# A change to a kernel

A Trainium2 kernel in raw Bass. Each change is traced through the code before it is run; then its result is given, and at the end why.

## The inputs

From the reference program:

~~~python
kernel_name = 'mk_audio_tower_d1_tok_audfeat256_r4_011a84'
~~~

The reference program's inputs, by name, type and shape:

~~~text
x: float32 [8, 375, 64]
L0_tok_l_in_w: float32 [192, 64]
L0_tok_l_in_b: float32 [192]
L0_tok_l_out_w: float32 [64, 64]
L0_tok_l_out_b: float32 [64]
L0_tok_ln1_g: float32 [64]
L0_tok_ln1_b: float32 [64]
L0_tok_ff_w1: float32 [256, 64]
L0_tok_ff_b1: float32 [256]
L0_tok_ff_w2: float32 [64, 256]
L0_tok_ff_b2: float32 [64]
L0_tok_ln2_g: float32 [64]
L0_tok_ln2_b: float32 [64]
L0_tok_m_in_w: float32 [192, 64]
L0_tok_m_in_b: float32 [192]
L0_tok_m_out_w: float32 [64, 64]
L0_tok_m_out_b: float32 [64]
L0_attn_W_Q: float32 [64, 64]
L0_attn_W_K: float32 [64, 64]
L0_attn_W_V: float32 [64, 64]
L0_ffn_Wq_pk: float32 [64, 512]
L0_ffn_pk_keys: float32 [2, 64, 8, 32]
L0_ffn_Wq: float32 [64, 512]
L0_ffn_keys_table: float32 [32768, 64]
L0_ffn_values_table: float32 [32768, 64]
L0_ffn_Wo: float32 [512, 64]
~~~

## The kernel

This version passes the check below. Parts that the changes do not touch are left out, as marked.

~~~python
from contextlib import ExitStack
import concourse.bass as bass
from concourse import mybir
import numpy as np
ALU = mybir.AluOpType
ACT = mybir.ActivationFunctionType
AX = mybir.AxisListType
F32 = mybir.dt.float32
F32R = mybir.dt.float32r
F16 = mybir.dt.float16
BF16 = mybir.dt.bfloat16
B, L, D = 8, 375, 64
NPAIR = B // 2
KSIZE = 32
LOUT = L - KSIZE + 1
NF = L // 2 + 1
S = NF + 1
XCH = 3
XROWS = L // XCH
H = 8
DH = D // H
QT = ((0, 95), (95, 94))
EPS = 1e-5
TT = ((0, 128), (128, 128), (256, 88))
NT = len(TT)
DFF = 4 * D
NKEY = 64
TOPK = 16
DKEY = 32
NCH = NKEY * NKEY // 128
NCAND = 100
NEG = -3.0e38
FAR = -30000.0
DELTA = 5e-7
CONST = {}
# ... lines 36 to 40 left out
NCONST = _at
WT = {}
# ... lines 43 to 47 left out
NWT = _at
BIAS = {n: i for i, n in enumerate(("bq1", "bk1", "bv1", "bo1", "g1", "b1", "fb1a", "fb1b", "fb2", "g2", "b2",
                                    "bq2", "bk2", "bv2", "bo2"))}
NBIAS = len(BIAS)
def audio_tower(nc, consts, xrows, xcols, weights, biases, pkw, wq, wo, tables, out):
    with ExitStack() as ctx:
        def sb(name, shape, dt=F32):
            return ctx.enter_context(nc.sbuf_tensor(name, shape, dt))
        ps = ctx.enter_context(nc.psum_tensor("ps", [128, 8, 512], F32))
# ... lines 57 to 62 left out
        def const(name):
            return cst[:, CONST[name][0]:CONST[name][1]]
        def weight(name):
            return wts[:, WT[name][0]:WT[name][1]]
        def bias(name):
            return bia[:, BIAS[name]:BIAS[name] + 1]
        token_mixer(nc, ps, hT, const, weight, bias, epst, cst, wts, bia, consts, xrows, xcols, weights, biases)
        retention(nc, ps, hT, x2T, epst, const, weight)
        product_key_attention(nc, ps, hT, x2T, const, pkw, wq, wo, tables, out)
def token_mixer(nc, ps, hT, const, weight, bias, epst, cst, wts, bia, consts, xrows, xcols, weights, biases):
    with ExitStack() as ctx:
        def sb(name, shape, dt=F32):
            return ctx.enter_context(nc.sbuf_tensor(name, shape, dt))
        def sem(name):
            return ctx.enter_context(nc.semaphore(name))
# ... lines 78 to 90 left out
        P = sb("P", [95, 4, 4, S])
        Z = sb("Z", [95, 4, 4])
        rz = sb("rz", [95, 4, 4])
        PT = sb("PT", [95, 2, 2, 4 * 95])
# ... lines 95 to 128 left out
        AHEAD = {pt0_ready: 1, pt1_ready: 1, pv_done: 1, oT_ready: 2}
        two = [slice(0, 2), slice(2, 4)]
        def bank2(b, width=S):
            return ps[:, b, 0:2 * width].rearrange("p (a s) -> p a s", a=2)
        with nc.Block() as block:
            @block.sync
            def _(sp_):
# ... lines 136 to 141 left out
                sp_.dma_start(cst[:, d1:s0], consts[:, d1:s0]).then_inc(s_const, 16)
                sp_.dma_start(wts[:, :], weights).then_inc(s_w, 16)
                sp_.dma_start(bia[:, :], biases).then_inc(s_w, 16)
                sp_.dma_start(cst[:, s0:NCONST], consts[:, s0:NCONST]).then_inc(s_sel, 16)
# ... lines 146 to 151 left out
                def feed_keys(par, p):
                    k = kT[:, p, :] if isinstance(p, int) else kT[:, bass.ds(p, 1), :].rearrange("p a s -> p (a s)")
                    nc.gpsimd.tensor_copy(kp[:, par, :], k).then_inc(kp_ready, 1)
                def feed_values(par, p):
                    for kt, (k0, kn) in enumerate(QT):
                        blocks = vz[0:kn, par, kt, :].rearrange("p (h x) -> p h x", h=H)
                        for b2 in range(2):
                            c0 = 64 * b2
                            v = vt[0:kn, kt, 128 * p + c0:128 * p + c0 + 64] if isinstance(p, int) else \
                                vt[0:kn, kt, bass.ds(p * 128 + c0, 64)]
                            nc.gpsimd.tensor_copy(blocks[:, :, c0:c0 + DH], v.rearrange("p (h d) -> p h d", h=H)).then_inc(vz_ready, 1)
# ... lines 163 to 184 left out
                def layer_norm(k, x, ready, n_ready, n):
                    for g in range(2):
                        pe.wait_ge(ready, n_ready + g)
                        nc.tensor.matmul(ps[:, g, 0:2 * S], const("mean"), x[:, two[g], :], start=True, stop=True).then_inc(mean_mm, 1)
                    for g in range(2):
                        pe.wait_ge(sqr_done, 2 * k + g + 1)
                        nc.tensor.matmul(ps[:, 2 + g, 0:2 * S], const("mean"), sqr[:, two[g], :], start=True, stop=True).then_inc(var_mm, 1)
# ... lines 192 to 212 left out
                def scores(par, t):
                    qt, b2, hf = t // 4, (t // 2) % 2, t % 2
                    q0, n = QT[qt]
                    for j in range(4):
                        mm = nc.tensor.matmul(ps[0:n, 2 * hf + j // 2, (j % 2) * S:(j % 2 + 1) * S],
                                              qz[:, par, b2, 4 * hf + j, q0:q0 + n], kp[:, par, :], start=True, stop=True)
                    mm.then_inc(score_done, 1)
                def turn_probabilities(k, t):
                    hf, n = t % 2, QT[t // 4][1]
                    pe.wait_ge(pn_ready, k + 1)
                    pe.wait_ge(pt0_ready, k + 1)
                    pe.wait_ge(pt1_ready, k + 1)
                    for j in range(4):
                        for kt, (k0, kn) in enumerate(QT):
                            mm = nc.tensor.transpose(ps[0:kn, 4 + kt, 95 * j:95 * j + n],
                                                     P[0:n, t % 4, j, k0:k0 + kn], const("eye")[0:n, 0:n])
                    mm.then_inc(ptr_done, 1)
# ... lines 230 to 319 left out
                def deviations(k):
                    for g in range(2):
                        act.wait_ge(cen_done, 2 * k + g + 1)
                        nc.scalar.activation(sqr[:, two[g], :], cen[:, two[g], :], ACT.Square).then_inc(sqr_done, 1)
                    for g in range(2):
                        act.wait_ge(var_mm, 2 * k + g + 1)
                        nc.scalar.activation(rstd[:, two[g], :], bank2(2 + g), ACT.Ln, bias=epst[:, :]).then_inc(log_done, 1)
                    for g in range(2):
                        act.wait_ge(log_done, 2 * k + g + 1)
                        nc.scalar.activation(rstd[:, two[g], :], rstd[:, two[g], :], ACT.Exp, scale=-0.5).then_inc(rstd_done, 1)
# ... lines 330 to 340 left out
                def exponentials(t):
                    hf, n = t % 2, QT[t // 4][1]
                    for j in range(4):
                        a = nc.scalar.activation(P[0:n, t % 4, j, :], ps[0:n, 2 * hf + j // 2, (j % 2) * S:(j % 2 + 1) * S],
                                                 ACT.Exp, bias=ebias[0:n, hf, j:j + 1], scale=DH ** -0.5,
                                                 accum_out=Z[0:n, t % 4, j:j + 1])
                    a.then_inc(exp_done, 1)
# ... lines 348 to 351 left out
                    def copy_turned(t):
                        act.wait_ge(ptr_done, 8 * p + t + 1)
                        nc.scalar.activation(PT[:, t % 2, 1, :], ps[0:95, 5, 0:380], ACT.Copy).then_inc(pt1_ready, 1)
                    def copy_output(qt):
                        q0, m = QT[qt]
                        act.wait_ge(pv_done, 8 * p + (4 * qt + 4) + 1)
                        nc.scalar.activation(oT[:, bass.ds(p, 1), q0:q0 + m].rearrange("p a s -> p (a s)"),
                                             ps[:, 6 + qt, 0:m], ACT.Identity, bias=bias("bv1")).then_inc(oT_ready, 1)
# ... lines 360 to 391 left out
            def _(dve):
                V = nc.vector
                def layer_norm(k, gain, shift):
                    for g in range(2):
                        dve.wait_ge(mean_mm, 2 * k + g + 1)
                        V.tensor_tensor(cen[:, two[g], :], x1[:, two[g], :], bank2(g), ALU.subtract).then_inc(cen_done, 1)
                    for g in range(2):
                        dve.wait_ge(rstd_done, 2 * k + g + 1)
                        V.scalar_tensor_tensor(sqr[:, two[g], :], cen[:, two[g], :], gain, rstd[:, two[g], :], ALU.mult, ALU.mult).then_inc(norm_done, 1)
                        dve.wait_ge(norm_done, 2 * k + g + 1)
                        V.tensor_scalar(x1[:, two[g], :], sqr[:, two[g], :], shift, None, ALU.add).then_inc(ln_done, 1)
# ... lines 403 to 416 left out
                def row_max(k, t):
                    hf, n = t % 2, QT[t // 4][1]
                    dve.wait_ge(score_done, k + 1)
                    V.tensor_reduce(negmax[0:n, hf, :].rearrange("p (b h) -> p b h", b=2),
                                    ps[0:n, 2 * hf:2 * hf + 2, 0:2 * S].rearrange("p b (h k) -> p b h k", h=2),
                                    AX.X, ALU.max, negate=True).then_inc(max_done, 1)
                    dve.wait_ge(max_done, k + 1)
                    V.tensor_scalar(ebias[0:n, hf, :], negmax[0:n, hf, :], DH ** -0.5, None, ALU.mult).then_inc(ebias_done, 1)
                def mask_queries(par, p, b2):
                    q = qT[:, p:p + 1, :] if isinstance(p, int) else qT[:, bass.ds(p, 1), :]
                    V.tensor_tensor(qz[:, par, b2, :, :], q.to_broadcast([128, H, S]),
                                    const("batch_head")[:, H * b2:H * b2 + H, None].to_broadcast([128, H, S]), ALU.mult).then_inc(qz_ready, 1)
# ... lines 429 to 436 left out
                        def copy_turned(t):
                            dve.wait_ge(ptr_done, 8 * p + t + 1)
                            V.tensor_copy(PT[:, t % 2, 0, :], ps[0:95, 4, 0:380]).then_inc(pt0_ready, 1)
# ... lines 440 to 516 left out
def retention(nc, ps, hT, x2T, epst, const, weight):
    with ExitStack() as ctx:
        def sb(name, shape, dt=F32):
            return ctx.enter_context(nc.sbuf_tensor(name, shape, dt))
        def sem(name):
            return ctx.enter_context(nc.semaphore(name))
# ... lines 523 to 536 left out
        def flat(a):
            return a.rearrange("p a s -> p (a s)")
        with nc.Block() as block:
            @block.tensor
            def _(pe):
                def layer_norm(k, ready, first):
                    for p in range(NPAIR):
                        if ready is not None:
                            pe.wait_ge(ready, first + 2 * p)
                        nc.tensor.matmul(ps[:, p, 0:LOUT], const("mean"), hT[:, p, :], start=True, stop=True).then_inc(mean_mm, 1)
                    for p in range(NPAIR):
                        pe.wait_ge(sqr_done, NPAIR * k + p + 1)
                        nc.tensor.matmul(ps[:, 4 + p, 0:LOUT], const("mean"), sqr[:, p, :], start=True, stop=True).then_inc(var_mm, 1)
# ... lines 550 to 568 left out
                def scores(b):
                    p, rows = b // 2, slice(64 * (b % 2), 64 * (b % 2) + 64)
                    pe.wait_ge(rot_ready, NPAIR + p + 1)
                    if b == 0:
                        pe.wait_ge(v_ready, NT)
                        pe.wait_ge(sin_done, 2 * NPAIR)
                    if b >= 2:
                        pe.wait_ge(dec_ready, NT * (b - 1))
                    for t, (t0, n) in enumerate(TT):
                        nc.tensor.matmul(ps[0:n, 3 * (b % 2) + t, 0:LOUT - t0], rqk[rows, 1, p, t0:t0 + n],
                                         rqk[rows, 0, p, t0:LOUT], start=True, stop=True).then_inc(score_mm, 1)
                def mix(b):
                    p, b2 = b // 2, b % 2
                    pe.wait_ge(dec_ready, NT * (b + 1))
                    if b >= 2:
                        pe.wait_ge(ret_done, b - 1)
                    for t, (t0, n) in enumerate(TT):
                        mm = nc.tensor.matmul(ps[64 * b2:64 * b2 + 64, 6 + b2, t0:LOUT],
                                              rv[0:n, t, 128 * p + 64 * b2:128 * p + 64 * b2 + 64],
                                              dec[0:n, b2, t, 0:LOUT - t0], start=(t == 0), stop=(t == NT - 1))
                    mm.then_inc(ret_mm, 1)
# ... lines 590 to 617 left out
            def _(pool):
                for w in range(2):
                    for p in range(NPAIR):
                        pool.wait_ge(raw_ready, NPAIR * w + p + 1)
                        if w == 1:
                            pool.wait_ge(rot_ready, p + 1)
                        nc.gpsimd.tensor_tensor(rcos[:, p, :], raw[:, w, p, :], const("cos"), ALU.mult).then_inc(cos_done, 1)
            @block.vector
            def _(dve):
                V = nc.vector
                def layer_norm(k):
                    for p in range(NPAIR):
                        dve.wait_ge(mean_mm, NPAIR * k + p + 1)
                        V.tensor_tensor(cen[:, p, :], hT[:, p, :], ps[:, p, 0:LOUT], ALU.subtract).then_inc(cen_done, 1)
                    for p in range(NPAIR):
                        dve.wait_ge(rlog_done, NPAIR * k + p + 1)
                        V.tensor_tensor(x2T[:, p, :], cen[:, p, :], rstd[:, p, :], ALU.mult).then_inc(ln_done, 1)
# ... lines 635 to 642 left out
                def decay(b):
                    for t, (t0, n) in enumerate(TT):
                        dve.wait_ge(score_mm, NT * b + t + 1)
                        if b >= 2:
                            dve.wait_ge(ret_mm, b - 1)
                        V.tensor_tensor(dec[0:n, b % 2, t, 0:LOUT - t0], ps[0:n, 3 * (b % 2) + t, 0:LOUT - t0],
                                        const("decay")[0:n, 0:LOUT - t0], ALU.mult).then_inc(dec_ready, 1)
                def add(b):
                    rows = slice(64 * (b % 2), 64 * (b % 2) + 64)
                    dve.wait_ge(ret_mm, b + 1)
                    V.tensor_tensor(hT[rows, b // 2, :], hT[rows, b // 2, :], ps[rows, 6 + b % 2, 0:LOUT], ALU.add).then_inc(ret_done, 1)
# ... lines 654 to 659 left out
def product_key_attention(nc, ps, hT, x2T, const, pkw, wq, wo, tables, out):
    with ExitStack() as ctx:
        def sb(name, shape, dt=F32):
            return ctx.enter_context(nc.sbuf_tensor("k_" + name, shape, dt))
        def sem(name):
            return ctx.enter_context(nc.semaphore("k_" + name))
        NDC = NCH // 2
        NSPLIT = NDC // 2
        WINDOW = (0, 2, 3, 1)
# ... lines 669 to 690 left out
        MX, AM, LOW, DT, EDT = range(5)
# ... lines 692 to 697 left out
        X = sb("X", [128, 2, 4, LOUT], F16)
        W = sb("W", [128, 8, 2, LOUT])
# ... lines 700 to 705 left out
        P = sb("P", [128, NT, LOUT])
# ... lines 707 to 709 left out
        PT = sb("PT", [128, NT, LOUT])
# ... lines 711 to 718 left out
        a_step, low_step, high_ready, low_ready, x_mm, x_ready = (
            sem("a_step"), sem("low_step"), sem("high_ready"), sem("low_ready"), sem("x_mm"), sem("x_ready"))
        log_mm, e_done, w_done, main_done = sem("log_mm"), sem("e_done"), sem("w_done"), sem("main_done")
        gains_mm, gains_ready, kv_ready, vw_mm, vw_ready, q_mm, qT_ready = (
            sem("gains_mm"), sem("gains_ready"), sem("kv_ready"), sem("vw_mm"), sem("vw_ready"), sem("q_mm"), sem("qT_ready"))
# ... lines 724 to 727 left out
        AHEAD = {q_mm: 1, gain_ready: 1, main_done: 8, y_done: 1}
        def ahead(s):
            return AHEAD[s]
        def wait_alone(eng, s, value):
            eng.wait_ge(s, value)
            eng.sem_inc(passed, 1)
        def score_area(t, pj):
            return ((4 + pj, 0), (4 + pj, 128), (MID1, 0))[t]
        def rounds(eng, body):
            with eng.Fori(0, H // 2) as hh:
                for slot in range(2):
                    body.head(hh, slot)
                    with eng.Fori(0, NPAIR) as pair:
                        for par in range(2):
                            g = hh * 8 + pair + 4 * slot
                            i = hh * 16 + pair * 2 + (8 * slot + par)
                            body.item(i, slot, par, g, pair)
        with nc.Block() as block:
            @block.sync
            def _(sync):
                def load(slot, head):
                    if isinstance(head, int):
                        t, q = tables[head], wq[:, head, :]
                    else:
                        t = tables[bass.ds(head, 1)].rearrange("a p c d -> p (a c) d")
                        q = wq[:, bass.ds(head, 1), :].rearrange("p a d -> p (a d)")
                    sync.dma_start(tab[:, slot, :, :], t).then_inc(s_tab[slot], 16)
                    sync.dma_start(wqh[:, slot, :], q).then_inc(s_tab[slot], 16)
                for s, n in AHEAD.items():
                    sync.sem_inc(s, n)
                sync.dma_start(const("dft")[0:DKEY, 0:128 * H], pkw[:, 0:128 * H]).then_inc(s_load, 16)
                sync.dma_start(pkw_sb[:, :, :].rearrange("p a b -> p (a b)"), pkw[:, 128 * H:256 * H]).then_inc(s_load, 16)
                load(0, 0)
                sync.dma_start(wos[:, :, :], wo).then_inc(s_wo, 16)
                load(1, 1)
                with sync.Fori(0, H // 2 - 1) as hh:
                    for slot in range(2):
                        wait_alone(sync, main_done, hh * (16 * NDC) + (8 * NDC * (slot + 1) + ahead(main_done)))
                        wait_alone(sync, q_mm, hh * 16 + (8 * (slot + 1) + ahead(q_mm)))
                        load(slot, hh * 2 + (slot + 2))
                sync.wait_ge(s_tab[0], 32 * (H // 2))
                sync.sem_inc(s_tab[0], 32)
            @block.tensor
            def _(pe):
                mm_, tr_ = nc.tensor.matmul, nc.tensor.transpose
                eye = const("eye")
                def similarities(n, par, head):
                    wait_alone(pe, xs_ready, n + 1)
                    for t, (t0, m) in enumerate(TT):
                        rhs = (wf[:, head, :, :] if isinstance(head, int) else wf[:, bass.ds(head, 1), :, :].rearrange("p a b k -> p (a b) k"))
                        mm = mm_(ps[0:m, MID0, 128 * t:128 * t + 128], xs[:, par, t0:t0 + m], rhs, start=True, stop=True)
                    mm.then_inc(sim_mm, 1)
                def turn_scores(n, r):
                    if r == 0:
                        pe.wait_ge(low_ready, n + 1)
                    else:
                        pe.wait_ge(x_ready, 2 * n + 1)
                    bank = ps[:, MID0, :].bitcast(F16)
                    for k in range(2):
                        for t, (t0, m) in enumerate(TT):
                            mm = tr_(bank[:, LOUT * k + t0:LOUT * k + t0 + m],
                                     spl[0:m, t, 2 * r + k:2 * r + k + 2, :, :].rearrange("p b x j -> p (b x j)"), eye16[0:m, 0:m])
                    mm.then_inc(x_mm, 1)
                def log_weights(i, par, d):
                    for k in range(2):
                        c = 2 * d + k
                        mm = mm_(ps[:, 2 * (d % 2) + k, 0:LOUT], sel[:, (c // 8) % 2, c % 8, :], X[:, par, c // 8, :], start=True, stop=True)
                    mm.then_inc(log_mm, 1)
                def table_sum(i, slot, par, d):
                    sums = ps[:, 4 + par, 0:LOUT]
                    at = 8 * WINDOW[d // 4] + 2 * (d % 4)
                    if d % 2 == 0:
                        pe.wait_ge(w_done, i * NDC + (d + 1))
                        for k in range(2):
                            mm = mm_(sums, tab[:, slot, at + k, :], W[:, d % 8, k, :], start=(d == 0 and k == 0), stop=False)
                    else:
                        pe.wait_ge(high_done, i * NSPLIT + (d // 2 + 1))
                        for k in range(2):
                            for t in (tab_high, tab_low):
                                mm_(sums, t[:, slot, at // 4, k, :], W_high[:, (d // 2) % 2, k, :], start=False, stop=False)
                        pe.wait_ge(low_done, i * NSPLIT + (d // 2 + 1))
                        for k in range(2):
                            mm = mm_(sums, tab_high[:, slot, at // 4, k, :], W_low[:, (d // 2) % 2, k, :], start=False,
                                     stop=(d == NDC - 1 and k == 1))
                    mm.then_inc(main_done, 1)
                def spread_gains(i, pj):
                    pe.wait_ge(y_done, i + ahead(y_done))
                    pe.wait_ge(gain_ready, i + ahead(gain_ready))
                    for t, (t0, m) in enumerate(TT):
                        mm = tr_(ps[:, MID1, t0:t0 + m], gain[0:m, pj, t:t + 1].to_broadcast([m, 128]), eye[0:m, 0:m])
                    mm.then_inc(gains_mm, 1)
                def queries(i, slot, par, pj):
                    wait_alone(pe, kv_ready, i + 1)
                    mm_(ps[64:128, 4 + pj, 0:LOUT], wqh[:, slot, :], xs[:, par, :], start=True, stop=True).then_inc(q_mm, 1)
                def project_values(i, head):
                    wait_alone(pe, kv_ready, i + 1)
                    rhs = wos[:, head, :] if isinstance(head, int) else wos[:, bass.ds(head, 1), :].rearrange("p a d -> p (a d)")
                    for t, (t0, m) in enumerate(TT):
                        mm = mm_(ps[0:m, MID1, 64 * t:64 * t + 64], kv[0:64, t0:t0 + m], rhs, start=True, stop=True)
                    mm.then_inc(vw_mm, 1)
                def attention_scores(i, pj, last=False):
                    if not last:
                        pe.wait_ge(qT_ready, i + 1)
                    wait_alone(pe, vw_ready, i + 1)
                    for t, (t0, m) in enumerate(TT):
                        keys = t0 + m
                        bank, c0 = score_area(t, pj)
                        mm_(ps[0:m, bank, c0:c0 + keys], qT[64:128, pj, t0:t0 + m], kv[64:128, 0:keys], start=True, stop=False)
                        mm = mm_(ps[0:m, bank, c0 + t0:c0 + keys], eyeb[0:m, 0:m], causb[0:m, 0:m], start=False, stop=True)
                    mm.then_inc(s_mm, 1)
                def turn_probabilities(i, pj):
                    pe.wait_ge(p_done, i + 1)
                    for kt, (k0, kn) in enumerate(TT):
                        bank, c0 = ((MID1, 0), (4 + pj, 0), (MID1, LOUT))[kt]
                        for t, (t0, m) in enumerate(TT):
                            if t >= kt:
                                mm = tr_(ps[0:kn, bank, c0 + t0 - k0:c0 + t0 - k0 + m], P[0:m, t, k0:k0 + kn], eye[0:m, 0:m])
                    mm.then_inc(pt_mm, 1)
                def attention_output(i):
                    pe.wait_ge(pt_ready, i + 1)
                    pe.wait_ge(pt1_ready, i + 1)
                    for t, (t0, m) in enumerate(TT):
                        for kt, (k0, kn) in enumerate(TT[:t + 1]):
                            mm = mm_(ps[0:m, MID1, 64 * t:64 * t + 64], PT[0:kn, kt, t0 - k0:t0 - k0 + m], vw[0:kn, kt, :],
                                     start=(kt == 0), stop=(kt == t))
                    mm.then_inc(y_mm, 1)
                pe.wait_ge(s_load, 32)
                for p in range(2):
                    mm = mm_(ps[0:64, p, 0:64], (pkw0, pkw_sb)[p][:, 0, 0:64], (pkw0, pkw_sb)[p][:, 0, 64:128], start=True, stop=True)
                mm.then_inc(wf_mm, 1)
                pe.wait_ge(wf_ready, 2)
                similarities(0, 0, 0)
                for p in range(2):
                    for h in range(1, H):
                        mm = mm_(ps[0:64, 2 + p, 64 * h:64 * h + 64], (pkw0, pkw_sb)[p][:, h, 0:64], (pkw0, pkw_sb)[p][:, h, 64:128], start=True, stop=True)
                    mm.then_inc(wf_mm, 1)
                pe.wait_ge(wf_ready, 3)
                for t, (t0, m) in enumerate(TT):
                    for p in range(NPAIR):
                        mm = tr_(ps[0:m, (0, 1, 4)[t], 128 * p:128 * p + 128], hT[:, p, t0:t0 + m], eye)
                    mm.then_inc(y_mm0, 1)
                pe.wait_ge(cast_done, 4)
                pe.wait_ge(zeroed, 6)
                pe.wait_ge(wf_ready, 4)
                turn_scores(0, 0)
                turn_scores(0, 1)
                pe.wait_ge(y_ready0, NT)
                log_weights(0, 0, 0)
                log_weights(0, 0, 1)
                for d in range(2):
                    pe.wait_ge(e_done, d + 1)
                    log_weights(0, 0, d + 2)
                pe.wait_ge(x_ready, 2)
                similarities(1, 1, 0)
                pe.wait_ge(s_wo, 16)
                class Body:
                    @staticmethod
                    def head(hh, slot):
                        wait_alone(pe, s_tab[slot], hh * 32 + 32)
                        wait_alone(pe, tab_low_ready, hh * 16 + (8 * slot + 8))
                    @staticmethod
                    def item(i, slot, par, g, pair):
                        nj = 1 - par
                        for d in range(NDC):
                            pe.wait_ge(e_done, i * NDC + (d + 3))
                            if d + 4 < NDC:
                                log_weights(i, par, d + 4)
                            else:
                                if d == NDC - 4:
                                    pe.wait_ge(x_ready, i * 2 + 3)
                                log_weights(i + 1, nj, d + 4 - NDC)
                            table_sum(i, slot, par, d)
                            if d == 0:
                                spread_gains(i, nj)
                            if d == 3:
                                queries(i, slot, par, nj)
                                project_values(i, g // 4 if par else ((g + 31) // 4) % 8)
                            if d == 6:
                                attention_scores(i, nj)
                            if d == 9:
                                turn_scores(i + 1, 0)
                            if d == 10:
                                turn_probabilities(i, nj)
                            if d == 12:
                                turn_scores(i + 1, 1)
                                attention_output(i)
                            if d == 14:
                                pe.wait_ge(x_ready, i * 2 + 4)
                                similarities(i + 2, par, (g + 1) // 4)
                rounds(pe, Body)
                n = H * B
                spread_gains(n, 1)
                project_values(n, H - 1)
                attention_scores(n, 1, last=True)
                turn_probabilities(n, 1)
                attention_output(n)
            @block.scalar
            def _(act):
                A = nc.scalar.activation
                def copy_similarities(n):
                    act.wait_ge(sim_mm, n + 1)
                    A(sS[:, 0:2, :, :], ps[:, MID0, 0:256], ACT.Copy)
                    A(sS[0:88, 2, :, :], ps[0:88, MID0, 256:384], ACT.Copy).then_inc(sim_ready, 1)
                def candidate_weights(n):
                    act.wait_ge(thr_ready, n * 6 + 6)
                    A(ecs[:, :, :], rc[:, :, :], ACT.Exp)
                    A(small[:, EDT, :], small[:, DT, :], ACT.Exp).then_inc(ecs_ready, 1)
                def high_part(n):
                    act.wait_ge(a_step, n * 3 + 3)
                    A(spl[:, :, 0:4, 0, :], aS[:, :, :, :, :].rearrange("p t u a j -> p t (u a) j"), ACT.Copy).then_inc(high_ready, 1)
                def copy_turned(n, par, r):
                    act.wait_ge(x_mm, n * 2 + (r + 1))
                    A(X[:, par, 2 * r:2 * r + 2, :], ps[:, MID0, :].bitcast(F16)[:, 0:2 * LOUT], ACT.Copy).then_inc(x_ready, 1)
                def exponentials(i, d):
                    act.wait_ge(main_done, i * NDC + (d - 7 + ahead(main_done)))
                    act.wait_ge(log_mm, i * NDC + (d + 1))
                    A(W[:, d % 8, :, :], ps[:, 2 * (d % 2):2 * (d % 2) + 2, 0:LOUT], ACT.Exp).then_inc(e_done, 1)
                def weights_high(i, d):
                    act.wait_ge(main_done, i * NDC + (d - 3 + ahead(main_done)))
                    act.wait_ge(w_done, i * NDC + (d + 1))
                    A(W_high[:, (d // 2) % 2, :, :], W[:, d % 8, :, :], ACT.Copy).then_inc(high_done, 1)
                def table_high(slot, loads, part):
                    act.wait_ge(s_tab[slot], loads * 32)
                    if isinstance(part, int):
                        o, rows = tab_high[:, slot, part, :, :], tab[:, slot, 4 * part + 2:4 * part + 4, :]
                    else:
                        o = tab_high[:, slot, bass.ds(part, 1), :, :].rearrange("p a k x -> p (a k) x")
                        rows = tab[:, slot, bass.ds(part * 4 + 2, 2), :]
                    A(o, rows, ACT.Copy).then_inc(tab_high_ready, 1)
                def copy_gains(i):
                    act.wait_ge(gains_mm, i + 1)
                    A(gains[:, :], ps[:, MID1, 0:LOUT], ACT.Copy).then_inc(gains_ready, 1)
                def copy_projected_values(i):
                    act.wait_ge(vw_mm, i + 1)
                    A(vw[:, 0:2, :], ps[:, MID1, 0:128], ACT.Copy)
                    A(vw[0:88, 2, :], ps[0:88, MID1, 128:192], ACT.Copy).then_inc(vw_ready, 1)
                def copy_queries(i, par, pj):
                    act.wait_ge(q_mm, i + (1 + ahead(q_mm)))
                    A(qT[64:128, par, :], ps[64:128, 4 + pj, 0:LOUT], ACT.Copy, scale=D ** -0.5).then_inc(qT_ready, 1)
                def probabilities(i, pj):
                    act.wait_ge(nmax_done, i * 3 + 3)
                    for t, (t0, m) in enumerate(TT):
                        bank, c0 = score_area(t, pj)
                        a = A(P[0:m, t, 0:t0 + m], ps[0:m, bank, c0:c0 + t0 + m], ACT.Exp, bias=nmax[0:m, t:t + 1],
                              accum_out=zz[0:m, t:t + 1])
                    a.then_inc(p_done, 1)
                def copy_turned_probabilities(i):
                    act.wait_ge(pt_mm, i + 1)
                    A(PT[:, 0, :], ps[:, MID1, 0:LOUT], ACT.Copy)
                    A(PT[0:88, 2, 0:88], ps[0:88, MID1, LOUT:LOUT + 88], ACT.Copy).then_inc(pt_ready, 1)
                act.wait_ge(wf_mm, 1)
                A(wf[:, 0, :, :], ps[0:64, 0:2, 0:64], ACT.Copy).then_inc(wf_ready, 1)
                act.wait_ge(zeroed, 6)
                copy_similarities(0)
                for p in range(2):
                    act.wait_ge(wf_mm, p + 2)
                    A(wf[:, 1:H, p, :], ps[0:64, 2 + p, 64:512].rearrange("p (h k) -> p h k", h=H - 1), ACT.Copy).then_inc(wf_ready, 1)
                for t, (t0, m) in enumerate(TT):
                    act.wait_ge(y_mm0, t + 1)
                    A(y[0:m, :, t, :], ps[0:m, (0, 1, 4)[t], :].rearrange("p (b d) -> p b d", b=B), ACT.Copy).then_inc(y_ready0, 1)
                candidate_weights(0)
                for part in range(8):
                    table_high(0, 1, part)
                high_part(0)
                copy_turned(0, 0, 0)
                exponentials(0, 0)
                class Body:
                    @staticmethod
                    def head(hh, slot):
                        pass
                    @staticmethod
                    def item(i, slot, par, g, pair):
                        nj = 1 - par
                        for d in range(NDC):
                            if d + 1 < NDC:
                                exponentials(i, d + 1)
                            else:
                                exponentials(i + 1, 0)
                            if d == 0:
                                copy_turned(i, par, 1)
                            if d == 2:
                                copy_similarities(i + 1)
                            if d == 4:
                                copy_gains(i)
                            if d == 7:
                                copy_queries(i, par, nj)
                                copy_projected_values(i)
                            if d == 9:
                                table_high(1 - slot, i // 16 + (1 + slot), pair * 2 + par)
                            if d == 10:
                                candidate_weights(i + 1)
                                high_part(i + 1)
                            if d == 11:
                                probabilities(i, nj)
                            if d == 13:
                                copy_turned(i + 1, nj, 0)
                            if d == 14:
                                copy_turned_probabilities(i)
                            if d % 2 == 1:
                                weights_high(i, d)
                rounds(act, Body)
                n = H * B
                exponentials(n, 1)
                copy_turned(n, 0, 1)
                copy_gains(n)
                copy_projected_values(n)
                probabilities(n, 1)
                copy_turned_probabilities(n)
                act.wait_ge(y_done, n + 1 + ahead(y_done))
                for t, (t0, m) in enumerate(TT):
                    act.dma_start(out[:, t0:t0 + m, :].rearrange("b t d -> t b d"), y[0:m, :, t, :]).then_inc(s_out, 16)
                act.wait_ge(s_out, 16 * NT)
            @block.gpsimd
            def _(pool):
                G = nc.gpsimd
                def centre_scores(n):
                    pool.wait_ge(thr_ready, n * 6 + 6)
                    for a in range(2):
                        G.tensor_tensor(aS[:, :, :, a, :], sS[:, :, a, :].rearrange("p t (u j) -> p t u j", u=2),
                                        off[:, :, a, None, None].to_broadcast([128, NT, 2, 32]), ALU.subtract).then_inc(a_step, 1)
                def low_part(n):
                    pool.wait_ge(high_ready, n + 1)
                    G.tensor_tensor(spl[:, :, 0:4, 1, :], aS[:, :, :, :, :].rearrange("p t u a j -> p t (u a) j"),
                                    spl[:, :, 0:4, 0, :], ALU.subtract).then_inc(low_step, 1)
                def weights_low(i, d):
                    pool.wait_ge(high_done, i * NSPLIT + (d // 2 + 1))
                    G.tensor_tensor(W_low[:, (d // 2) % 2, :, :], W[:, d % 8, :, :], W_high[:, (d // 2) % 2, :, :].bitcast(F32),
                                    ALU.subtract).then_inc(low_done, 1)
                def table_low(slot, head, part):
                    pool.wait_ge(tab_high_ready, head * 8 + (part + 1))
                    o, high = (a[:, slot, bass.ds(part, 1), :, :].rearrange("p a k x -> p (a k) x") for a in (tab_low, tab_high))
                    G.tensor_tensor(o, tab[:, slot, bass.ds(part * 4 + 2, 2), :], high.bitcast(F32), ALU.subtract).then_inc(tab_low_ready, 1)
                pool.wait_ge(zeroed, 6)
                centre_scores(0)
                low_part(0)
                class Body:
                    @staticmethod
                    def head(hh, slot):
                        pass
                    @staticmethod
                    def item(i, slot, par, g, pair):
                        for d in range(NDC):
                            if d % 2 == 1:
                                weights_low(i, d)
                            if d == 7:
                                centre_scores(i + 1)
                            if d == 9:
                                low_part(i + 1)
                            if d == 13:
                                table_low(1 - slot, i // 8 + 1, pair * 2 + par)
                rounds(pool, Body)
            @block.vector
            def _(dve):
                V = nc.vector
                def take_tokens(par, pair):
                    s = x2T[64 * par:64 * par + 64, pair, :] if isinstance(pair, int) else \
                        x2T[64 * par:64 * par + 64, bass.ds(pair, 1), :].rearrange("p a s -> p (a s)")
                    V.tensor_copy(xs[:, par, :], s).then_inc(xs_ready, 1)
                STEPS = 6 + 6 + 6 + 2 + 3 + 3 + 3
                def halves_max(n, second):
                    if second:
                        wait_alone(dve, top_step, n * STEPS + 12)
                    else:
                        wait_alone(dve, sim_ready, n + 1)
                    for t, (t0, m) in enumerate(TT):
                        for p in range(2):
                            o = top[0:m, t, p, 8:16] if second else top[0:m, t, p, 0:8]
                            V.max(o, (rp if second else sS)[0:m, t, p, :]).then_inc(top_step, 1)
                def halves_drop(n):
                    wait_alone(dve, top_step, n * STEPS + 6)
                    for t, (t0, m) in enumerate(TT):
                        for p in range(2):
                            V.match_replace(rp[0:m, t, p, :], top[0:m, t, p, 0:8], sS[0:m, t, p, :], NEG).then_inc(top_step, 1)
                def candidates(n):
                    dve.wait_ge(top_step, n * STEPS + 18)
                    for r, c, lo, hi, k in ((0, 0, 0, 4, 16), (1, 64, 4, 16, 3)):
                        V.tensor_tensor(cand[:, :, c:c + (hi - lo) * k].rearrange("p t (a b) -> p t a b", b=k),
                                        top[:, :, 1, lo:hi, None].to_broadcast([128, NT, hi - lo, k]),
                                        top[:, :, 0, None, 0:k].to_broadcast([128, NT, hi - lo, k]), ALU.add).then_inc(top_step, 1)
                def sums_max(n, second):
                    wait_alone(dve, top_step, n * STEPS + (26 if second else 20))
                    for t in range(NT):
                        o = fin[:, t, 8:16] if second else fin[:, t, 0:8]
                        V.max(o, (rc if second else cand)[:, t, :]).then_inc(top_step, 1)
                def sums_drop(n):
                    wait_alone(dve, top_step, n * STEPS + 23)
                    for t in range(NT):
                        V.match_replace(rc[:, t, :], fin[:, t, 0:8], cand[:, t, :], NEG).then_inc(top_step, 1)
                def threshold(n):
                    dve.wait_ge(top_step, n * STEPS + STEPS)
                    mx = fin[:, :, 0]
                    V.tensor_reduce(small[:, AM, :], top[:, :, :, :].rearrange("p t a k -> p t (a k)"), AX.X, ALU.max,
                                    apply_absolute_value=True).then_inc(thr_ready, 1)
                    V.tensor_tensor(rc[:, :, :], cand[:, :, :], fin[:, :, 0:1].to_broadcast([128, NT, NCAND]), ALU.subtract).then_inc(thr_ready, 1)
                    dve.wait_ge(thr_ready, n * 6 + 1)
                    V.scalar_tensor_tensor(small[:, LOW, :], small[:, AM, :], -DELTA, fin[:, :, 15], ALU.mult, ALU.add).then_inc(thr_ready, 1)
                    dve.wait_ge(thr_ready, n * 6 + 3)
                    V.scalar_tensor_tensor(small[:, MX, :], mx, -80.0, small[:, LOW, :], ALU.add, ALU.max).then_inc(thr_ready, 1)
                    dve.wait_ge(thr_ready, n * 6 + 4)
                    V.tensor_tensor(small[:, DT, :], small[:, MX, :], mx, ALU.subtract)
                    V.tensor_copy(off[:, :, 1], top[:, :, 1, 0]).then_inc(thr_ready, 1)
                    V.tensor_tensor(off[:, :, 0], small[:, MX, :], top[:, :, 1, 0], ALU.subtract).then_inc(thr_ready, 1)
                def clamp_scores(n):
                    dve.wait_ge(a_step, n * 3 + 2)
                    V.tensor_scalar(aS[:, :, :, :, :], aS[:, :, :, :, :], -NEG, FAR, ALU.min, ALU.max).then_inc(a_step, 1)
                def repeat_block(n):
                    dve.wait_ge(low_step, n + 1)
                    V.tensor_copy(spl[:, :, 4, :, :], spl[:, :, 0, :, :]).then_inc(low_ready, 1)
                def softmax_sum(n):
                    dve.wait_ge(ecs_ready, n + 1)
                    for t in range(NT):
                        V.scalar_tensor_tensor(ecs[:, t, :], cand[:, t, :], small[:, MX, t:t + 1], ecs[:, t, :], ALU.is_ge, ALU.mult,
                                               accum_out=zs[:, t:t + 1]).then_inc(z_done, 1)
                def token_gain(n, par):
                    dve.wait_ge(z_done, n * 3 + 3)
                    V.reciprocal(zs[:, :], zs[:, :]).then_inc(rz_z, 1)
                    dve.wait_ge(rz_z, n + 1)
                    V.tensor_tensor(gain[:, par, :], small[:, EDT, :], zs[:, :], ALU.mult).then_inc(gain_ready, 1)
                def weights(i, d):
                    dve.wait_ge(e_done, i * NDC + (d + 1))
                    V.scalar_tensor_tensor(W[:, d % 8, :, :], W[:, d % 8, :, :], 1.0, W[:, d % 8, :, :],
                                           ALU.is_ge, ALU.mult).then_inc(w_done, 1)
                def scale_sums(i, pj):
                    dve.wait_ge(gains_ready, i + 1)
                    dve.wait_ge(main_done, i * NDC + ahead(main_done))
                    V.tensor_tensor(kv[:, :], ps[:, 4 + pj, 0:LOUT], gains[:, :], ALU.mult).then_inc(kv_ready, 1)
                def row_max(i, pj):
                    dve.wait_ge(s_mm, i + 1)
                    for t, (t0, m) in enumerate(TT):
                        bank, c0 = score_area(t, pj)
                        V.tensor_reduce(nmax[0:m, t:t + 1], ps[0:m, bank, c0:c0 + t0 + m], AX.X, ALU.max, negate=True).then_inc(nmax_done, 1)
                def row_sum(i):
                    dve.wait_ge(p_done, i + 1)
                    V.reciprocal(rz[:, :], zz[:, :]).then_inc(rz_ready, 1)
                def copy_turned_probabilities(i, pj):
                    dve.wait_ge(pt_mm, i + 1)
                    V.tensor_copy(PT[:, 1, 0:216], ps[:, 4 + pj, 0:216]).then_inc(pt1_ready, 1)
                def add_output(i, b):
                    dve.wait_ge(y_mm, i + 1)
                    for t, (t0, m) in enumerate(TT):
                        o = y[0:m, b, t, :] if isinstance(b, int) else y[0:m, bass.ds(b, 1), t, :].rearrange("p a d -> p (a d)")
                        a = V.scalar_tensor_tensor(o, ps[0:m, MID1, 64 * t:64 * t + 64], rz[0:m, t:t + 1], o, ALU.mult, ALU.add)
                    a.then_inc(y_done, 1)
                def cast(o, name):
                    V.tensor_copy(o, const(name)).then_inc(cast_done, 1)
                take_tokens(0, 0)
                take_tokens(1, 0)
                V.memset(wf[:, H, :, :], 0.0).then_inc(wf_ready, 1)
                V.memset(ps[:, 5, :], 0.0).then_inc(zeroed, 1)
                V.memset(qT[:, 1, :], 0.0).then_inc(zeroed, 1)
                V.memset(sS[:, 2, :, :], 0.0).then_inc(zeroed, 1)
                V.memset(top[:, 2, :, :], 0.0).then_inc(zeroed, 1)
                V.memset(gain[:, :, :], 0.0).then_inc(zeroed, 1)
                V.memset(zz[:, :], 1.0).then_inc(zeroed, 1)
                cast(sel[:, :, :, :].rearrange("p w c m -> p (w c m)"), "sel")
                cast(eye16[:, :], "eye")
                cast(eyeb[:, :], "eye")
                cast(causb[:, :], "causal")
                dve.wait_ge(zeroed, 6)
                halves_max(0, False)
                halves_drop(0)
                halves_max(0, True)
                candidates(0)
                sums_max(0, False)
                sums_drop(0)
                sums_max(0, True)
                threshold(0)
                clamp_scores(0)
                softmax_sum(0)
                token_gain(0, 0)
                repeat_block(0)
                dve.wait_ge(tab_high_ready, 8)
                for part in range(8):
                    V.tensor_tensor(tab_low[:, 0, part, :, :], tab[:, 0, 4 * part + 2:4 * part + 4, :],
                                    tab_high[:, 0, part, :, :].bitcast(F32), ALU.subtract).then_inc(tab_low_ready, 1)
                class Body:
                    @staticmethod
                    def head(hh, slot):
                        pass
                    @staticmethod
                    def item(i, slot, par, g, pair):
                        nj = 1 - par
                        for d in range(NDC):
                            weights(i, d)
                            if d == 2:
                                halves_max(i + 1, False)
                            if d == 3:
                                halves_drop(i + 1)
                            if d == 4:
                                halves_max(i + 1, True)
                            if d == 5:
                                scale_sums(i, nj)
                                candidates(i + 1)
                            if d == 6:
                                sums_max(i + 1, False)
                                sums_drop(i + 1)
                            if d == 7:
                                sums_max(i + 1, True)
                            if d == 8:
                                threshold(i + 1)
                            if d == 9:
                                clamp_scores(i + 1)
                            if d == 10:
                                row_max(i, nj)
                            if d == 11:
                                repeat_block(i + 1)
                            if d == 12:
                                row_sum(i)
                                softmax_sum(i + 1)
                            if d == 13:
                                token_gain(i + 1, nj)
                                dve.wait_ge(q_mm, i + 1 + ahead(q_mm))
                                take_tokens(par, (pair + 1) % 4)
                            if d == 14:
                                copy_turned_probabilities(i, nj)
                            if d == 15:
                                add_output(i, pair * 2 if par else ((pair + 3) % 4) * 2 + 1)
                rounds(dve, Body)
                n = H * B
                scale_sums(n, 1)
                row_max(n, 1)
                row_sum(n)
                copy_turned_probabilities(n, 1)
                add_output(n, B - 1)
def _constants():
    c = np.zeros((128, NCONST), np.float32)
    def put(name, a):
        lo, hi = CONST[name]
        a = np.asarray(a, np.float64 if a.dtype == np.float64 else np.float32)
        c[:a.shape[0], lo:hi] = a.reshape(a.shape[0], -1)
    l = np.arange(L).reshape(XCH, XROWS)[:, :, None]
    ang = 2.0 * np.pi * ((l * np.arange(NF)[None, None, :]) % L) / L
    put("dft", np.concatenate([np.cos(ang), np.sin(ang)], 2).transpose(1, 0, 2))
    pos = np.arange(S)[:, None].astype(np.float64)
    div = np.exp(np.arange(0, D, 2) * (-np.log(10000.0) / D))
    pe = np.zeros((S, D), np.float32)
    pe[:, 0::2] = np.sin(pos * div)
    pe[:, 1::2] = np.cos(pos * div)
    put("pe", np.concatenate([pe.T, pe.T], 0))
    put("eye", np.eye(128, dtype=np.float32))
    p = np.arange(128)
    put("mean", (p[:, None] // D == p[None, :] // D) / np.float32(D))
    put("batch_head", (p[:, None] // DH == np.arange(2 * H)[None, :]).astype(np.float32))
    rot = np.zeros((128, 128), np.float32)
    rot[p[1::2], p[0::2]] = -1.0
    rot[p[0::2], p[1::2]] = 1.0
    put("rot", rot)
    inv = (np.float32(1.0) / np.float32(10000.0) ** (np.arange(0, D, 2, dtype=np.float32) / np.float32(D))).astype(np.float32)
    angles = np.arange(LOUT, dtype=np.float32)[None, :] * np.repeat(inv, 2)[:, None]
    put("cos", np.tile(np.cos(angles), (2, 1)))
    put("sin", np.tile(np.sin(angles), (2, 1)))
    diff = np.arange(LOUT)[None, :] - p[:, None]
    put("decay", np.where(diff >= 0, np.exp(np.maximum(diff, 0).astype(np.float32) * np.float32(np.log(0.96875))), 0.0).astype(np.float32))
    put("causal", np.where(p[None, :] > p[:, None], -1.0e30, 0.0).astype(np.float32))
    m = np.arange(128)
    sel = np.zeros((128, 2, 8, 128), np.float32)
    for swapped in range(2):
        for c8 in range(8):
            for part in (0, 32):
                sel[64 * swapped + part + m % 32, swapped, c8, m] = 1.0
                sel[64 * (1 - swapped) + part + 4 * c8 + m // 32, swapped, c8, m] = 1.0
    put("sel", sel)
    return c
def _pair(w):
    z = np.zeros((128, 128), w.dtype)
    z[:64, :64] = w
    z[64:, 64:] = w
    return z
def _twice(w):
    return np.concatenate([w, w], 0)
def _arrays(i):
    t = {k[7:]: np.asarray(v) for k, v in i.items() if k.startswith("L0_tok_")}
    x = np.asarray(i["x"])
    a = {}
    a["consts"] = _constants()
    a["xrows"] = x.reshape(B, XCH, XROWS, D).transpose(2, 1, 0, 3)
    a["xcols"] = x.transpose(0, 2, 1).reshape(NPAIR, 128, L).transpose(1, 0, 2)
    li, mi = t["l_in_w"], t["m_in_w"]
    blocks = {
        "q1": _pair(li[:D].T), "k1": _pair(li[D:2 * D].T), "v1": _pair(li[2 * D:].T), "o1": _pair(t["l_out_w"].T),
        "q2": _pair(mi[:D].T), "k2": _pair(mi[D:2 * D].T), "v2": _pair(mi[2 * D:].T), "o2": _pair(t["m_out_w"].T),
        "f1": _twice(t["ff_w1"].T), "f2": t["ff_w2"].T.reshape(2, 128, D).transpose(1, 0, 2).reshape(128, 2 * D),
        "rq": _pair(np.asarray(i["L0_attn_W_Q"])), "rk": _pair(np.asarray(i["L0_attn_W_K"])),
        "rv": _pair(np.asarray(i["L0_attn_W_V"])),
    }
    a["weights"] = np.concatenate([blocks[n] for n in WT], 1)
    lb, mb = t["l_in_b"], t["m_in_b"]
    cols = {
        "bq1": lb[:D], "bk1": lb[D:2 * D], "bv1": lb[2 * D:], "bo1": t["l_out_b"], "g1": t["ln1_g"], "b1": t["ln1_b"],
        "fb1a": t["ff_b1"][:128], "fb1b": t["ff_b1"][128:], "fb2": t["ff_b2"], "g2": t["ln2_g"], "b2": t["ln2_b"],
        "bq2": mb[:D], "bk2": mb[D:2 * D], "bv2": mb[2 * D:], "bo2": t["m_out_b"],
    }
    a["biases"] = np.stack([cols[n] if cols[n].size == 128 else _twice(cols[n]) for n in BIAS], 1)
    wpk = np.asarray(i["L0_ffn_Wq_pk"]).reshape(D, 2, H, DKEY).transpose(3, 1, 2, 0)
    pk = np.asarray(i["L0_ffn_pk_keys"]).transpose(3, 0, 2, 1)
    a["pkw"] = np.concatenate([wpk, pk], 3).reshape(DKEY, 16 * 128)
    a["wq"] = np.asarray(i["L0_ffn_Wq"]).reshape(D, H, D)
    a["wo"] = np.asarray(i["L0_ffn_Wo"]).reshape(H, D, D).transpose(1, 0, 2)
    tab = np.concatenate([np.asarray(i["L0_ffn_values_table"]), np.asarray(i["L0_ffn_keys_table"])], 1)
    tab = tab.reshape(H, 2, 8, 4, 2, 32, 128)
    a["tables"] = tab.transpose(0, 3, 5, 4, 1, 2, 6).reshape(H, 128, NCH, 128)
    return {k: np.ascontiguousarray(v) for k, v in a.items()}
def kernel(**inputs):
    import concourse.bacc as _bacc
    from concourse.bass_utils import run_bass_kernel_spmd as _run
    nc = _bacc.Bacc("TRN2", target_bir_lowering=False, num_devices=1)
    arrays, args = {}, {}
    for name, a in _arrays(inputs).items():
        arrays[f"in_{name}"] = a
        args[name] = nc.dram_tensor(f"in_{name}", a.shape, mybir.dt.from_np(a.dtype), kind="ExternalInput").ap()
    args["out"] = nc.dram_tensor("out_0", (B, LOUT, D), F32, kind="ExternalOutput").ap()
    audio_tower(nc, **args)
    r = _run(nc, [arrays], core_ids=[0])
    return r.results[0]["out_0"]
~~~

## The check

Each version is built for the chip and then run in the instruction-level simulator with its race detector on. The run must end, and the outputs must be finite and agree with the reference within bounds. A version can fail by a data race, a semaphore race, a deadlock, NaN or inf, wrong values, a read of memory that it has not written, or a refusal by the build. The simulator fills memory that was never written with NaN and refuses most reads of bytes that still belong to an earlier tile.

## Change 1, to the kernel above

~~~diff
--- before.py
+++ after.py
@@ -875,7 +875,7 @@
                 log_weights(0, 0, 0)
                 log_weights(0, 0, 1)
                 for d in range(2):
-                    pe.wait_ge(e_done, d + 1)
+                    pe.wait_ge(w_done, d + 1)
                     log_weights(0, 0, d + 2)
                 pe.wait_ge(x_ready, 2)
                 similarities(1, 1, 0)
@@ -889,7 +889,7 @@
                     def item(i, slot, par, g, pair):
                         nj = 1 - par
                         for d in range(NDC):
-                            pe.wait_ge(e_done, i * NDC + (d + 3))
+                            pe.wait_ge(w_done, i * NDC + (d + 3))
                             if d + 4 < NDC:
                                 log_weights(i, par, d + 4)
                             else:
@@ -1145,7 +1145,7 @@
                     V.tensor_tensor(gain[:, par, :], small[:, EDT, :], zs[:, :], ALU.mult).then_inc(gain_ready, 1)
                 def weights(i, d):
                     dve.wait_ge(e_done, i * NDC + (d + 1))
-                    V.scalar_tensor_tensor(W[:, d % 8, :, :], W[:, d % 8, :, :], 1.0, W[:, d % 8, :, :],
+                    V.scalar_tensor_tensor(W[:, d % 8, :, :], ps[:, 2 * (d % 2):2 * (d % 2) + 2, 0:LOUT], 0.0, W[:, d % 8, :, :],
                                            ALU.is_ge, ALU.mult).then_inc(w_done, 1)
                 def scale_sums(i, pj):
                     dve.wait_ge(gains_ready, i + 1)
@@ -1244,6 +1244,8 @@
                                 add_output(i, pair * 2 if par else ((pair + 3) % 4) * 2 + 1)
                 rounds(dve, Body)
                 n = H * B
+                weights(n, 0)
+                weights(n, 1)
                 scale_sums(n, 1)
                 row_max(n, 1)
                 row_sum(n)
~~~

### Trace

1. The hunks, in order.
 - PE prologue: the wait before `log_weights(0, 0, d + 2)` moves from `e_done` to `w_done`, values 1 and 2. It guards banks 0-3.
 - PE `item`: the wait at each d moves from `e_done` to `w_done`, value 16i+d+3.
 - DVE `weights`: in0 becomes `ps[:, 2 * (d % 2):2 * (d % 2) + 2, 0:LOUT]`, the threshold 0.0; in1 and out stay `W[:, d % 8]`.
 - DVE tail: `weights(n, 0)` and `weights(n, 1)` with n=64.

2. Operand legality. in0 is [128,2,344] fp32 in PSUM, in1 and out [128,2,344] in SBUF. The Trainium skill's PSUM page allows VectorE one PSUM tensor input; there is one. Out coincides with in1 element for element. Legal.

3. Does the DVE read see the right log? `weights(i, d)` waits `e_done` at 16i+d+1. ACT's `exponentials` reached that after `log_mm` at 16i+d+1, so PE's write is complete. The next write to that bank pair is `log_weights` for d+2, at PE step d-2, behind `w_done` 16i+(d-2)+3 = 16i+d+1, which is `weights(i, d)` itself. In the prologue, log 2 into banks 0-1 waits `w_done` 1, log 3 into banks 2-3 waits 2. Closed.

4. Did `e_done` also protect ACT's read? Each `w_done` increment follows a DVE wait on the same-numbered `e_done`, so the new wait implies the old one. At the same time ACT may read d+1: the other bank pair. ACT and DVE never meet in one bank. `w_done` has one incrementing engine. Closed.

5. Can the prologue lock? PE waits `w_done` 1 after both `turn_scores`. DVE must finish its prologue: `sim_ready`, `a_step`, `ecs_ready`, `low_step`, `tab_high_ready` 8 come from ACT and Pool work placed before `exponentials(0, 0)`, fed by earlier PE work. `e_done` 1 needs `log_mm` 1, already issued. `weights(0, 1)` needs ACT step 0, `log_mm` 2, issued. PE then continues; `x_ready` 2 comes from ACT step 0 and both `x_mm` are issued. No cycle.

6. Can the loop lock? PE step p now needs DVE steps up to p+1 complete, plus `weights(p+2)`. So a DVE task at step s may depend only on PE steps up to s-2.
 - s=2 `halves_max`: similarities from the previous item's d=14.
 - s=5 `scale_sums`: gains from PE 0, and the previous item's sums.
 - s=9 `clamp_scores`: Pool 7, behind ACT `weights_high(7)` and ACT 7's `q_mm`, `vw_mm` from PE 3; its main_done wait needs table_sum(3).
 - s=10 `row_max`: PE 6.
 - s=11 `repeat_block`: ACT 10, whose `exponentials(11)` needs the log from PE 7.
 - s=12 `row_sum`: ACT 11, log from PE 8.
 - s=14: `pt_mm` from PE 10.
 - s=15 `add_output`: `y_mm` from PE 12.
 All hold. The tightest are s=14 and s=15. PE 14 needs `weights(i+1, 0)`, so s=15, so PE 12; PE 12 needs `pt_ready` and `pt1_ready`, from ACT 14 (log 15, PE 11) and DVE 14. `x_ready` 2i+3 at PE 12 comes from ACT 13, fed by PE 9 and the log of PE 10. Closed.

7. Forward chain of `weights(d)` itself: ACT step d-1 needs log d, issued at PE d-4, which needs `weights(d-2)`. Strictly earlier. Closed.

8. Last item, i=63. PE d=14 waits 1025, d=15 waits 1026. The body gives 1024; the two tail calls supply the rest. `e_done` 1025 comes from ACT 63's step 15, 1026 from `exponentials(n, 1)`; logs come from PE 12 and 13. PE then writes logs 2 and 3 of item 64 after those reads; nobody reads them. W slots 0 and 1 were freed by ACT's `main_done` waits. Without the tail calls PE would hang; they are present and match.

9. Values. Is log >= 0 the same mask as exp(log) >= 1? It differs only where log is a tiny negative number whose exp rounds to 1, about -3e-8. `small[:, LOW, :]` lies DELTA·AM = 5e-7·AM below the sixteenth sum, so selected entries sit above zero by that less the fp16 split error. The low part's subnormal spacing is about 6e-8, so with a very small AM the split error can reach that margin, and if the two masks differ at all, it is at a borderline candidate. The -60000 entries give exp 0 times 0: finite. AM depends on inputs not printed, so a small risk of wrong values remains.

10. Later readers: `weights_high`, `weights_low` and even `table_sum` read W after `w_done`, and W still holds the masked exp.

11. Weighing. The riskiest new access is DVE's read of log banks 0-3 against PE's refill; `pe.wait_ge(w_done, i * NDC + (d + 3))` closes it, and the tail calls close the hang. Left over is the borderline mask at small scores. The forecast is a pass.

Verdict before the run: it passes the check (chance of passing: 88 in 100).

### Result

The version passed the check. It also gave the right result on a Trainium2 chip.

## Why change 1 passed

A near version deadlocked:

~~~text
DeadlockException: Deadlock detected!
simulate(): machine quiescent with 28 timeline(s) still parked — deadlock:
  core 0 I-3105: parked on SemWait { wait: SyncWait { sync_type: semaphore, id: 216, ant_name: Some("k_w_done"), wait_mode: sem_ge_reg, wait_value: None, wait_reg: Some("PE_tmp_3102") }, receive_overhead_ns: 29 }
  core 0 I-3993: parked on SemWait { wait: SyncWait { sync_type: semaphore, id: 218, ant_name: Some("k_gains_mm"), wait_mode: sem_ge_imm, wait_value: Some(65), wait_reg: None }, receive_overhead_ns: 8 }
[cut]
~~~

From that version to this one:

~~~diff
--- before.py
+++ after.py
@@ -1245,4 +1245,6 @@
                 rounds(dve, Body)
                 n = H * B
+                weights(n, 0)
+                weights(n, 1)
                 scale_sums(n, 1)
                 row_max(n, 1)
~~~

The edit could most easily have broken at the end of the rounds. PE now gates each refill of the log banks with `pe.wait_ge(w_done, i * NDC + (d + 3))`, two `weights` calls past its own step. At i=63, d=14 and d=15 this asks for 1025 and 1026, while 64 items of 16 calls give 1024. `weights(n, 0)` and `weights(n, 1)` supply the missing two. Their `e_done` 1025 and 1026 come from ACT's last body step and `exponentials(n, 1)`, and the logs for those from PE's d=12 and d=13, so no cycle forms.

The near version differs only by those two calls. Its message shows a PE register wait parked on `k_w_done`, and another wait parked on `k_gains_mm` at 65. The latter is `copy_gains(n)`, whose increment `spread_gains(n, 1)` stands on PE behind the rounds. The message prints no value for the first wait; the count makes 1025 the likely one.

The deciding rule comes from the code: every awaited count needs its increment. The move to `w_done` is also needed because DVE now reads the log banks. `weights(i, d)` must finish before PE writes log d+2 into the same pair. With the old `e_done` wait nothing would order those two (not run).

The trace in hindsight. The forecast was right. Step 8 decided it: 1024 from the body against 1025 and 1026 awaited. Step 3 closed the bank reuse.

Step 6 is false in "The tightest are s=14 and s=15". `halves_max` at s=2 waits on ACT step 2, behind `exponentials(i, 3)`, whose log comes from the previous item's PE d=15. That leaves one step, the same as s=15, while s=14 leaves two. It still closes.

Step 9, "It differs only where log is a tiny negative number", guesses a correctly rounded exp; the Trainium skill's ScalarE page measures up to 165 ULP on [1,2). The doubt about small AM is settled for these inputs by the pass and by the separate chip result, not for others.

To carry over. When a producer's refill wait moves to a semaphore raised by a later consumer, and the producer runs ahead past the last item, count that consumer's total increments against the last awaited values and look for tail calls that supply the difference.
